# A change to a kernel

A Trainium2 kernel in raw Bass. Each change is traced through the code before it is run; then its result is given, and at the end why.

## The inputs

From the reference program:

~~~python
kernel_name = 'mk_decoder_preln_d1_seqx_r2_efd7c8'
~~~

The reference program's inputs, by name, type and shape:

~~~text
x: float32 [4, 1024, 512]
ctx_1024: float32 [4, 1024, 512]
L0_attn_Wq: float32 [512, 512]
L0_attn_bq: float32 [512]
L0_attn_Wk: float32 [512, 512]
L0_attn_bk: float32 [512]
L0_attn_Wv: float32 [512, 512]
L0_attn_bv: float32 [512]
L0_attn_Wf: float32 [512, 512]
L0_attn_bf: float32 [512]
L0_xattn_Wq_w: float32 [512, 512]
L0_xattn_Wq_b: float32 [512]
L0_xattn_Wk_w: float32 [512, 512]
L0_xattn_Wk_b: float32 [512]
L0_xattn_Wv_w: float32 [512, 512]
L0_xattn_Wv_b: float32 [512]
L0_xattn_Wo_w: float32 [512, 512]
L0_xattn_Wo_b: float32 [512]
L0_xattn_pos_emb: float32 [32, 64]
L0_ffn_ln_g: float32 [512]
L0_ffn_ln_b: float32 [512]
L0_ffn_bn_g: float32 [512]
L0_ffn_bn_b: float32 [512]
L0_ffn_bn_mean: float32 [512]
L0_ffn_bn_var: float32 [512]
L0_ffn_Wr: float32 [512, 8]
L0_ffn_br: float32 [8]
L0_ffn_W_down: float32 [8, 512, 64]
L0_ffn_b_down: float32 [8, 64]
L0_ffn_W_up: float32 [8, 64, 512]
L0_ffn_b_up: float32 [8, 512]
~~~

## The kernel

This version passes the check below. Parts that the changes do not touch are left out, as marked.

~~~python
from contextlib import ExitStack
import concourse.bass as bass
from concourse import mybir
F32 = mybir.dt.float32
U32 = mybir.dt.uint32
ALU = mybir.AluOpType
ACT = mybir.ActivationFunctionType
AX = mybir.AxisListType
B, SEQ, D = 4, 1024, 512
ROWS = B * SEQ
ROW_TILES = ROWS // 128
KT = D // 128
HEADS, DH = 16, 32
A_HEADS = B * HEADS
A_SCALE = 8.0
E, H = 8, 64
N_LOADS = 15
EPS = 1e-5
D_HEAD = DH
NPOS = 64
QT = 128
QUAD = 4 * QT
WIDTH = 14
EIGHTS = 1.5 * 2.0 ** 26
GATE_ORDER = [4, 3, 2, 1, 0, 5, 6, 7]
GATE_SLOT = [3, 2, 1, 0, 4, 5, 6, 7]
CHAIN = [(2, 3), (1, 2), (0, 1), (4, 0), (6, 5), (7, 6)]
BENDS = [(0, 4, 0, -4.0, -1.0, 7), (0, 3, 4, -6.0, -1.0, 6), (0, 2, 7, -8.0, -1.0, 5), (0, 1, 9, -10.0, -1.0, 4),
         (5, 3, 10, 0.0, 1.0, 9), (6, 2, 13, -2.0, 1.0, 10), (7, 1, 15, -4.0, 1.0, 11)]
SCALE = 1.0 / float(DH) ** 0.5
def allocators(nc, ctx):
    sems = []
    def sb(name, shape, dt=F32):
        return ctx.enter_context(nc.sbuf_tensor(name, shape, dt))
    def ps(name, shape, dt=F32):
        return ctx.enter_context(nc.psum_tensor(name, shape, dt))
    def sem(name, at_first=0):
        sems.append((ctx.enter_context(nc.semaphore(name)), at_first))
        return sems[-1][0]
    return sb, ps, sem, sems
def open_block(nc, ctx, sems):
    def clear():
        for s, _ in sems:
            nc.gpsimd.sem_clear(s)
        nc.all_engine_barrier()
    for s, at_first in sems:
        if at_first:
            nc.gpsimd.sem_inc(s, at_first)
    nc.all_engine_barrier()
    ctx.callback(clear)
    return ctx.enter_context(nc.Block())
def slots(sem, name, at_first=1):
    return [sem(f"{name}{x}", at_first) for x in range(2)]
def dma_slots(sem, name):
    return slots(sem, name, 16)
def norm_buffers(sb, sem, name):
    t = {n: [sb(f"{name}_{n}{x}", [128, m]) for x in range(2)] for n, m in (("stats", 6), ("mv", 2), ("std", 1), ("rstd", 1))}
    for n in ("s_stats", "s_mv", "s_var", "s_std", "s_rstd"):
        t[n] = slots(sem, f"{name}_{n}")
    t["s_held"] = sem(f"{name}_held")
    return t
def norm_measure(nc, dve, t, x, j, rows):
    nc.vector.bn_stats(t["stats"][x][:, :], rows).then_inc(t["s_stats"][x], 1)
    dve.wait_ge(t["s_stats"][x], j + 2)
    dve.sem_inc(t["s_held"], 1)
    nc.vector.bn_aggr(t["mv"][x][:, :], t["stats"][x][:, :]).then_inc(t["s_mv"][x], 1)
    dve.wait_ge(t["s_mv"][x], j + 2)
    nc.vector.tensor_scalar(t["mv"][x][:, 1:2], t["mv"][x][:, 1:2], EPS, None, ALU.add).then_inc(t["s_var"][x], 1)
def norm_root(nc, act, t, x, j):
    act.wait_ge(t["s_var"][x], j + 2)
    nc.scalar.activation(t["std"][x][:, :], t["mv"][x][:, 1:2], ACT.Sqrt).then_inc(t["s_std"][x], 1)
def norm_scale(nc, dve, t, x, j, out, rows):
    dve.wait_ge(t["s_std"][x], j + 2)
    nc.vector.reciprocal(t["rstd"][x][:, :], t["std"][x][:, :]).then_inc(t["s_rstd"][x], 1)
    dve.wait_ge(t["s_rstd"][x], j + 2)
    return nc.vector.tensor_scalar(out, rows, t["mv"][x][:, 0:1], t["rstd"][x][:, 0:1], ALU.subtract, ALU.mult)
def build_memory_projections(nc, ctx_t, wk_t, bk, wv_t, bv, k_heads, v_heads):
    with ExitStack() as ctx:
# ... lines 79 to 90 left out
        GROUPS = 16
# ... lines 92 to 141 left out
        def drain(eng, copy, scaled, mine):
            with eng.Fori(0, B) as b:
                for g in mine:
                    n = g % 4
                    eng.wait_ge(s_acc[n], 4 * b + g // 4 + 1)
                    eng.wait_ge(s_out[n], 16 * (4 * b + g // 4 + 1))
                    if g < 8:
                        ins = scaled(out_sb[n][:, :].rearrange("p (i j) -> p i j", i=8), acc[n][:, :].rearrange("p (j i) -> p i j", i=8))
                    else:
                        ins = copy(out_sb[n][:, :], acc[n][:, :])
                    ins.then_inc(s_sb[n], 1)
        @block.vector
        def _(dve):
            nc.vector.memset(ones[:, :], 1.0).then_inc(s_ones, 1)
            drain(dve, nc.vector.tensor_copy, lambda o, a: nc.vector.tensor_scalar(o, a, SCALE, None, ALU.mult), range(0, GROUPS, 2))
        @block.scalar
        def _(act):
            drain(act, nc.scalar.copy, lambda o, a: nc.scalar.activation(o, a, ACT.Copy, scale=SCALE), range(1, GROUPS, 2))
        @block.gpsimd
        def _(pool):
            pass
def row_tile(a, j, x):
    return a[bass.ds((2 * j + x) * 128, 128), :]
def build_self_projections(nc, x_rows, wq, bq, wk, bk, wv, bv, xn_rows, q_heads, k_heads, v_heads, ident_dram):
    with ExitStack() as ctx:
# ... lines 167 to 180 left out
        norm = norm_buffers(sb, sem, "s_n")
# ... lines 182 to 209 left out
        def _(dve):
            nc.vector.memset(ones[:, :], 1.0).then_inc(s_ones, 1)
            with dve.Fori(0, ROW_TILES // 2) as j:
# ... lines 213 to 215 left out
                for x in range(2):
                    dve.wait_ge(s_xnout[x], 16 * (j + 1))
                    dve.wait_ge(s_turn[x], j + 1)
                    norm_scale(nc, dve, norm, x, j, xn[x][:, :], xt[x][:, :]).then_inc(s_xn[x], 1)
                for x in range(2):
                    dve.wait_ge(s_mm[x], j + 2)
# ... lines 222 to 280 left out
        def _(pool):
            pass
def build_self_attention(nc, q_heads, k_heads, v_heads, ctx_rows, ident_dram):
    with ExitStack() as ctx:
# ... lines 285 to 302 left out
        s_score, s_exp, s_pv, s_taken, s_turned, s_rden, s_norm = (
            sem(f"a_s{n}") for n in ("score", "exp", "pv", "taken", "turned", "rden", "norm"))
        s_out = slots(sem, "a_out", 0)
        block = open_block(nc, ctx, sems)
        last = A_HEADS - 1
        EARLY = {1: 2, 2: 2, 3: 2, 4: 1, 5: 1}
        def heads(eng, step):
            step(0, 0)
            with eng.Fori(0, A_HEADS // 2 - 2) as j:
                step(2 * j + 1, 1)
                step(2 * j + 2, 0)
            step(last - 2, 1)
            step(last - 1, 0)
            step(last, 1)
        def first(i, n=1):
            return isinstance(i, int) and i < n
        def final(i, n=1):
            return isinstance(i, int) and i > last - n
        @block.sync
        def _(sp):
            sp.dma_start(ident[:, :], ident_dram).then_inc(s_const, 16)
            def load(i, s):
                if not first(i, 2):
                    sp.wait_ge(s_score, 8 * i - 8)
                for dst, src in ((qs[s], q_heads), (ks[s], k_heads)):
                    for at in (0, 64):
                        sp.dma_start(dst[at:at + DH, :], src[bass.ds(i, 1)].rearrange("a d t -> (a d) t")).then_inc(s_qk[s], 16)
                if not first(i, 2):
                    sp.wait_ge(s_pv, 8 * i - 8)
                sp.dma_start(vs[s][:, :, 0:DH], v_heads[bass.ds(i, 1)].rearrange("a p c d -> (a p) c d")).then_inc(s_v[s], 16)
            def row(i, s):
                sp.wait_ge(s_neg, i + 1)
                for n in range(2):
                    dst = qs[s][64 * n + DH:64 * n + DH + 1, n * 512:(n + 1) * 512]
                    sp.dma_start(dst.rearrange("a (q t) -> a q t", t=8), negmax[s][n * 64:(n + 1) * 64, :]).then_inc(s_row, 16)
            def send(i, s):
                sp.wait_ge(s_norm, i + 1)
                for half in range(2):
                    dst = ctx_rows[bass.ds(i * 64, 64), :].rearrange("r (t h d) -> r t h d", t=8, h=2)
                    sp.dma_start(dst[:, :, half, :], o_sb[s][half * 64:(half + 1) * 64, :, :]).then_inc(s_out[s], 16)
            def step(i, s):
                if not first(i):
                    send(i - 1, 1 - s)
                if not final(i):
                    row(i + 1, 1 - s)
                if not final(i, 2):
                    load(i + 2, s)
# ... lines 350 to 358 left out
        def _(pe):
            pe.wait_ge(s_const, 16)
            def peak(i, s, t):
                if t == 0:
                    pe.wait_ge(s_qk[s], 64 * (i // 2 + 1))
                if not (first(i) and t == 0):
                    pe.wait_ge(s_max, 8 * i + t)
                for n in range(2):
                    at = 64 * n
                    mm = nc.tensor.matmul(peak_ps[:, n, :], qs[s][at:at + DH, t:SEQ:8], ks[s][at:at + DH, n * 512:(n + 1) * 512],
                                          start=True, stop=True)
                mm.then_inc(s_peak, 1)
            def score(i, s, c):
                if c == 0:
                    pe.wait_ge(s_row, 32 * (i + 1))
                if not (first(i) and c == 0):
                    pe.wait_ge(s_exp, 8 * i + c)
                for n in range(2):
                    at, to = 64 * n, 64 * n + DH + 1
                    mm = nc.tensor.matmul(turned_ps[:, n, :], ks[s][at:to, c * 128:(c + 1) * 128], qs[s][at:to, n * 512:(n + 1) * 512],
                                          start=True, stop=True)
                mm.then_inc(s_score, 1)
            def values(i, s, c):
                pe.wait_ge(s_exp, 8 * i + c + 1)
                if c == 0:
                    pe.wait_ge(s_v[s], 16 * (i // 2 + 1))
                    if not first(i):
                        pe.wait_ge(s_taken, i)
                for n in range(2):
                    mm = nc.tensor.matmul(out_ps[:, n, :], vs[s][:, c, :], probs[c % 2][:, n * 512:(n + 1) * 512],
                                          start=(c == 0), stop=(c == 7))
                mm.then_inc(s_pv, 1)
            def turn_out(i):
                pe.wait_ge(s_taken, i + 1)
                if not first(i):
                    pe.wait_ge(s_norm, i)
                for t in range(8):
                    mm = nc.tensor.matmul(outT_ps[:, t, 0:DH + 1], outT[:, t * QT:(t + 1) * QT], ident[0:DH + 1, 0:DH + 1],
                                          start=True, stop=True)
                mm.then_inc(s_turned, 1)
            def step(i, s):
                t = 0
                for c in range(8):
                    score(i, s, c)
                    ahead = 0 if final(i) else EARLY.get(c, 0)
                    if c == 0 and not first(i):
                        values(i - 1, 1 - s, 7)
                    if c == 2 and not first(i):
                        turn_out(i - 1)
                    if ahead:
                        peak(i + 1, 1 - s, t)
                        t += 1
                    if c:
                        values(i, s, c - 1)
                    if ahead == 2:
                        peak(i + 1, 1 - s, t)
                        t += 1
# ... lines 416 to 421 left out
        def _(dve):
# ... lines 423 to 426 left out
            def top(i, s, t):
                dve.wait_ge(s_peak, 8 * i + t + 1)
                nc.vector.tensor_reduce(rowmax[s][:, t:t + 1], peak_ps[:, :, :], AX.XY, ALU.max).then_inc(s_max, 1)
            def negate(i, s):
                dve.wait_ge(s_max, 8 * i + 8)
                if not first(i, 2):
                    dve.wait_ge(s_row, 32 * (i - 1))
                nc.vector.tensor_scalar(negmax[s][:, :], rowmax[s][:, :], -1.0, None, ALU.mult).then_inc(s_neg, 1)
            def take(i):
                dve.wait_ge(s_pv, 8 * i + 8)
                if not first(i):
                    dve.wait_ge(s_turned, i)
                nc.vector.tensor_copy(outT[:, :], out_ps[0:DH + 1, :, :].rearrange("p a b -> p (a b)")).then_inc(s_taken, 1)
            def norm(i, s):
                dve.wait_ge(s_turned, i + 1)
                if not first(i):
                    dve.wait_ge(s_norm, i)
                nc.vector.reciprocal(rden[:, :], outT_ps[:, :, DH]).then_inc(s_rden, 1)
                dve.wait_ge(s_rden, i + 1)
                if not first(i, 2):
                    dve.wait_ge(s_out[s], 32 * (i // 2))
                nc.vector.tensor_tensor(o_sb[s][:, :, :], outT_ps[:, :, 0:DH], rden[:, :].unsqueeze(2).to_broadcast([128, 8, DH]),
                                        ALU.mult).then_inc(s_norm, 1)
            def step(i, s):
                if not first(i):
                    take(i - 1)
                if not final(i):
                    for t in range(4):
                        top(i + 1, 1 - s, t)
                if not first(i):
                    norm(i - 1, 1 - s)
                if not final(i):
                    for t in range(4, 8):
                        top(i + 1, 1 - s, t)
                    negate(i + 1, 1 - s)
# ... lines 462 to 468 left out
        def _(act):
            def expo(i, c):
                act.wait_ge(s_score, 8 * i + c + 1)
                if not first(8 * i + c if isinstance(i, int) else i, 2):
                    act.wait_ge(s_pv, 8 * i + c - 1)
                nc.scalar.activation(probs[c % 2][:, :], turned_ps[:, :, :].rearrange("p a b -> p (a b)"), ACT.Exp,
                                     scale=A_SCALE).then_inc(s_exp, 1)
            def step(i, s):
                for c in range(8):
                    expo(i, c)
            heads(act, step)
        @block.gpsimd
        def _(pool):
            pass
# ... lines 483 to 600 left out
        def _(pool):
            pass
def build_cope_attention(nc, q_heads, k_heads, v_heads, pos_emb, digit_rows, table_rows, reach, ident_dram):
    with ExitStack() as ctx:
        sb, ps, sem, sems = allocators(nc, ctx)
        ident, neg_ident = sb("c_ident", [128, 128]), sb("c_negident", [128, 128])
        before, upto = sb("c_before", [128, 128]), sb("c_upto", [128, 128])
# ... lines 608 to 636 left out
        soft_ps = ps("c_softps", [128, 512])
# ... lines 638 to 644 left out
        s_tablesb, s_gate, s_lift, s_anchorsb, s_over, s_base, s_exp, s_norm = (
            sem(f"c_s{n}") for n in ("tablesb", "gate", "lift", "anchorsb", "over", "base", "exp", "norm"))
# ... lines 647 to 651 left out
        last = quads_in_all - 1
        PRODUCTS, LINKS = 2 + len(BENDS), len(CHAIN)
        def quads(eng, step):
            step(0, 0)
            with eng.Fori(0, last // 2 - 1) as j:
                step(2 * j + 1, 1)
                step(2 * j + 2, 0)
            step(last - 2, 1)
            step(last - 1, 0)
            step(last, 1)
        def final(i, n=1):
            return isinstance(i, int) and i > last - n
        def after(eng, s, count):
            if not (isinstance(count, int) and count <= 0):
                eng.wait_ge(s, count)
        def columns(i, t):
            return place[i][:, :, t * QT:(t + 1) * QT]
        def picked(m, keys=None):
            a = pick_ps[:, :, m, :]
            if keys is None:
                return a
            return a.unsqueeze(1).to_broadcast([128, keys, 4, 32])
        def split(a):
            return a.rearrange("p k (b r) -> p k b r", r=32)
        @block.sync
        def _(sp):
            sp.dma_start(ident[:, :], ident_dram).then_inc(s_const, 16)
            sp.dma_start(emb[:, 8:8 + NPOS], pos_emb).then_inc(s_const, 16)
            def load_a(i, s):
                head = i // 2
                after(sp, s_gateps, 8 * i)
                sp.dma_start(q_a[0:D_HEAD, :], q_heads[bass.ds(head, 1), :, s * QUAD:(s + 1) * QUAD]
                             .rearrange("a d t -> (a d) t")).then_inc(s_qka, 16)
                sp.dma_start(k_a[0:D_HEAD, :], k_heads[bass.ds(head, 1)].rearrange("a d t -> (a d) t")).then_inc(s_qka, 16)
            def load_b(i, s):
                head = i // 2
                after(sp, s_logit, 4 * i - 4)
                for at in (0, 64):
                    sp.dma_start(q_b[s][at:at + D_HEAD, :], q_heads[bass.ds(head, 1), :, s * QUAD:(s + 1) * QUAD]
                                 .rearrange("a d t -> (a d) t")).then_inc(s_qkb[s], 16)
                    sp.dma_start(k_b[s][at:at + D_HEAD, :], k_heads[bass.ds(head, 1)].rearrange("a d t -> (a d) t")).then_inc(s_qkb[s], 16)
                after(sp, s_pv, 4 * i - 4)
                sp.dma_start(v[s][:, :, 0:D_HEAD], v_heads[bass.ds(head, 1)].rearrange("a p c d -> (a p) c d")).then_inc(s_v[s], 16)
            def send_tables(i, s):
                for n in range(2):
                    sp.wait_ge(s_tablesb, 2 * i + n + 1)
                    sp.dma_start(table_rows[s, n * 128:(n + 1) * 128, :], table_sb[n][:, :]).then_inc(s_tablerows, 16)
            def load_table(i, s):
                after(sp, s_pickps, 4 * i - 4)
                sp.sem_inc(s_tablefree, 1)
                sp.wait_ge(s_tablerows, 32 * (i + 1))
                src = table_rows[s].rearrange("(m a) (l x) -> l a m x", a=16, l=8)
                for l in range(8):
                    sp.dma_start(table[s][l * 16:(l + 1) * 16, l, :, :], src[l, :, 0:WIDTH, :]).then_inc(s_tableload, 16)
            def send_digits(i, s):
                sp.wait_ge(s_anchorsb, i + 1)
                sp.dma_start(digit_rows[s].rearrange("t p j -> p t j"), anchor_rows[:, :].rearrange("p (t j) -> p t j", t=4))\
                    .then_inc(s_digitrows, 16)
            def load_hot(i, s, t):
                x = t % 2
                after(sp, s_pickps, 4 * i + t - 1)
                if t == 0:
                    sp.sem_inc(s_hotfree, 1)
                    sp.wait_ge(s_digitrows, 16 * (i + 1))
                src = digit_rows[s, t].rearrange("(l h) j -> l (h j)", l=8).unsqueeze(1).to_broadcast([8, 16, 2048])
                sp.dma_start(hot[x][:, :, :], src).then_inc(s_hotload[x], 16)
            def step(i, s):
                load_hot(i, s, 2)
                if not final(i):
                    load_b(i + 1, 1 - s)
                load_hot(i, s, 3)
                if not final(i, 2):
                    load_a(i + 2, s)
                if not final(i):
                    send_digits(i + 1, 1 - s)
                    load_hot(i + 1, 1 - s, 0)
                    load_hot(i + 1, 1 - s, 1)
                if not final(i, 2):
                    send_tables(i + 2, s)
                    load_table(i + 2, s)
            sp.wait_ge(s_init, 6)
            load_a(0, 0)
            load_b(0, 0)
            send_tables(0, 0)
            load_a(1, 1)
            send_digits(0, 0)
            load_hot(0, 0, 0)
            load_hot(0, 0, 1)
            load_table(0, 0)
            send_tables(1, 1)
            load_table(1, 1)
            quads(sp, step)
        @block.tensor
        def _(pe):
# ... lines 746 to 752 left out
            def tables(i, n):
                if n == 0:
                    pe.wait_ge(s_qka, 32 * (i + 1))
                    after(pe, s_anchorsb, i)
                else:
                    pe.wait_ge(s_tablesb, 2 * i + 1)
                nc.tensor.matmul(gate_ps[:, :], knots[:, 8 * n:8 * n + 8, :].rearrange("p m a -> p (m a)"), q_a[:, :],
                                 start=True, stop=True).then_inc(s_tableps, 1)
            def gates(i, n):
                if n == 0:
                    pe.wait_ge(s_tablesb, 2 * i + 2)
                else:
                    pe.wait_ge(s_gate, 8 * i + n)
                key = GATE_ORDER[n]
                nc.tensor.matmul(gate_ps[:, :], k_a[:, key * 128:(key + 1) * 128], q_a[:, :], start=True, stop=True).then_inc(s_gateps, 1)
            def places(i, s):
                pe.wait_ge(s_gate, 8 * i + 8)
                pe.wait_ge(s_chain, LINKS * (i + 1))
                nc.tensor.matmul(gate_ps[:, :], before[:, :], place[s][:, 7, :], start=True, stop=False)
                nc.tensor.matmul(gate_ps[:, :], upto[:, :], place[s][:, 4, :], start=False, stop=True).then_inc(s_placeps, 1)
            def turn_anchor(i):
                pe.wait_ge(s_near, i + 1)
                pe.wait_ge(s_anchor, i + 1)
                for t in range(4):
                    mm = nc.tensor.matmul(gate_ps[:, t * QT:(t + 1) * QT],
                                          anchor[:, t * QT:(t + 1) * QT], ident[:, :],
                                          start=True, stop=True)
                mm.then_inc(s_anchorps, 1)
            def pick(i, s, t, turn=None):
                n = 4 * i + t
                pe.wait_ge(s_hot, n + 1)
                if t == 0:
                    pe.wait_ge(s_tableload, 128 * (i + 1))
                after(pe, s_prod, PRODUCTS * n)
                for h in range(16):
                    if h == 8 and turn is not None:
                        turn_anchor(turn)
                    for g in range(4):
                        rows, lanes = slice(32 * g, 32 * g + 32), slice(2 * g, 2 * g + 2)
                        mm = nc.tensor.matmul(pick_ps[:, g, 0:WIDTH, h:32:16], hot[t % 2][rows, h, :],
                                              table[s][rows, lanes, :, t * 16 + h].rearrange("p l m -> p m l"),
                                              start=True, stop=True)
                mm.then_inc(s_pickps, 1)
            def logits(i, s, t):
                n = 4 * i + t
                if t == 0:
                    pe.wait_ge(s_qkb[s], 64 * (i // 2 + 1))
                after(pe, s_less, n)
                for key in (0, 4, 1, 5, 2, 6, 3, 7):
                    at = 64 * (key // 4)
                    mm = nc.tensor.matmul(score_ps[:, key, :], k_b[s][at:at + D_HEAD, key * 128:(key + 1) * 128],
                                          q_b[s][at:at + D_HEAD, t * QT:(t + 1) * QT], start=(key % 4 == 0), stop=False)
                mm.then_inc(s_logit, 1)
            def add_cope(n, x):
                pe.wait_ge(s_add, (PRODUCTS - 1) * (n + 1))
                for half in range(2):
                    mm = nc.tensor.matmul(score_ps[:, 4 * half:4 * half + 4, :], ident[:, :], total[x][:, 4 * half:4 * half + 4, :],
                                          start=False, stop=True)
                mm.then_inc(s_scored, 1)
            def turn_peak(n, x):
                pe.wait_ge(s_peak, n + 1)
                after(pe, s_norm, n)
                nc.tensor.matmul(soft_ps[:, 0:128], peak[x][:, :], ident[:, :], start=True, stop=False)
                nc.tensor.matmul(soft_ps[:, 0:128], start_at[x][:, :], ident[:, :], start=False, stop=True).then_inc(s_peakps, 1)
            def bases(n, x):
                pe.wait_ge(s_rowmax, n + 1)
                nc.tensor.matmul(soft_ps[:, 128:256], ident[:, :], start_at[x][:, :], start=True, stop=False)
                nc.tensor.matmul(soft_ps[:, 128:256], rowmax[x][:, 0:1].to_broadcast([128, 128]), neg_ident[:, :],
                                 start=False, stop=True).then_inc(s_baseps, 1)
            def values(n, x, s, i=None):
                pe.wait_ge(s_exp, n + 1)
                if i is not None:
                    pe.wait_ge(s_v[s], 16 * (i // 2 + 1))
                for key in range(8):
                    mm = nc.tensor.matmul(soft_ps[:, 256:256 + D_HEAD + 1], probs[x][:, key, :], v[s][:, key, :],
                                          start=(key == 0), stop=(key == 7))
                mm.then_inc(s_pv, 1)
            def pieces(i, t, at):
                if t == 0 and at < 5 and not final(i):
                    gates(i + 1, at)
                elif t == 1 and at < 3 and not final(i):
                    gates(i + 1, at + 5)
                elif t == 3 and at < 2 and not final(i, 2):
                    tables(i + 2, at)
            def step(i, s):
                for t in range(4):
                    n, x = 4 * i + t, t % 2
                    behind = not (isinstance(n, int) and n == 0)
                    ahead = not final(i)
                    if behind:
                        add_cope(n - 1, 1 - x)
                    if ahead:
                        pieces(i, t, 0)
                    if behind:
                        turn_peak(n - 1, 1 - x)
                    if ahead:
                        pieces(i, t, 1)
                    if behind:
                        bases(n - 1, 1 - x)
                    if ahead:
                        pieces(i, t, 2)
                        if t == 2:
                            places(i + 1, 1 - s)
                    logits(i, s, t)
                    if ahead:
                        pieces(i, t, 3)
                    if behind:
                        if t == 0:
                            values(n - 1, 1 - x, 1 - s)
                        elif t == 1:
                            values(n - 1, 1 - x, s, i)
                        else:
                            values(n - 1, 1 - x, s)
                    if ahead:
                        pieces(i, t, 4)
                    if t < 3:
                        pick(i, s, t + 1, i + 1 if t == 2 and ahead else None)
                    elif ahead:
                        pick(i + 1, 1 - s, 0)
                    if ahead:
                        pieces(i, t, 5)
            for n in range(2):
                tables(0, n)
            for n in range(8):
                gates(0, n)
            places(0, 0)
            turn_anchor(0)
            for n in range(2):
                tables(1, n)
            pick(0, 0, 0)
            quads(pe, step)
            add_cope(4 * last + 3, 1)
            turn_peak(4 * last + 3, 1)
            bases(4 * last + 3, 1)
            values(4 * last + 3, 1, 1)
        @block.scalar
        def _(act):
            act.wait_ge(s_init, 6)
            def keep_table(i, n):
                act.wait_ge(s_tableps, 2 * i + n + 1)
                after(act, s_tablerows, 32 * i)
                nc.scalar.activation(table_sb[n][:, :].rearrange("p (l t h) -> p l t h", l=8, t=4),
                                     gate_ps[:, :].rearrange("p (t l h) -> p l t h", t=4, l=8), ACT.Copy).then_inc(s_tablesb, 1)
            def gate(i, s, n):
                act.wait_ge(s_gateps, 8 * i + n + 1)
                nc.scalar.activation(place[s][:, GATE_SLOT[n], :], gate_ps[:, :], ACT.Tanh, scale=0.5).then_inc(s_gate, 1)
            def lift(i, s, n):
                act.wait_ge(s_gate, 8 * i + 4 * n + 4)
                a = place[s][:, 4 * n:4 * n + 4, :]
                nc.scalar.activation(a, a, ACT.Identity, bias=ones[:, 0:1]).then_inc(s_lift, 1)
            def keep_anchor(i):
                act.wait_ge(s_anchorps, i + 1)
                after(act, s_digitrows, 16 * i)
                nc.scalar.activation(anchor_rows[:, :], gate_ps[:, :], ACT.Copy).then_inc(s_anchorsb, 1)
            def past(i, s, t):
                n, x = 4 * i + t, t % 2
                act.wait_ge(s_placed, 4 * i + 2 * (t // 2) + 2)
                after(act, s_add, (PRODUCTS - 1) * (n - 1))
                for k, (key, keys, at, knot, sign, _) in enumerate(BENDS):
                    ins = nc.scalar.activation(over[x][:, at:at + keys, :], place[s][:, key:key + keys, t * QT:(t + 1) * QT], ACT.Relu,
                                               scale=sign, bias=thresholds[:, k:k + 1])
                ins.then_inc(s_over, 1)
            def keep_base(n, x):
                act.wait_ge(s_baseps, n + 1)
                nc.scalar.activation(base[x][:, :], soft_ps[:, 128:256], ACT.Copy).then_inc(s_base, 1)
            def expo(n, x):
                act.wait_ge(s_less, n + 1)
                nc.scalar.activation(probs[x][:, :, :], probs[x][:, :, :], ACT.Exp).then_inc(s_exp, 1)
            def norm(i, s, t):
                n, x = 4 * i + t, t % 2
                act.wait_ge(s_rden, n + 1)
                after(act, s_out[x], 16 * (2 * i + t // 2))
                nc.scalar.activation(o_sb[x][:, :], soft_ps[:, 256:256 + D_HEAD], ACT.Copy, scale=rden[x][:, :]).then_inc(s_norm, 1)
                act.wait_ge(s_norm, n + 1)
                act.dma_start(reach(i, s, t), o_sb[x][:, :]).then_inc(s_out[x], 16)
            def step(i, s):
                ahead = not final(i)
                for t in range(4):
                    n, x = 4 * i + t, t % 2
                    behind = not (isinstance(n, int) and n == 0)
                    def aside(at):
                        if t == 0 and at < 5 and ahead:
                            gate(i + 1, 1 - s, at)
                        elif t == 1 and at < 3 and ahead:
                            gate(i + 1, 1 - s, at + 5)
                        elif t == 3 and at < 2 and not final(i, 2):
                            keep_table(i + 2, at)
                    aside(0)
                    aside(1)
                    if behind:
                        keep_base(n - 1, 1 - x)
                    aside(2)
                    if behind:
                        expo(n - 1, 1 - x)
                    if t == 1 and ahead:
                        lift(i + 1, 1 - s, 1)
                    aside(3)
                    aside(4)
                    if t == 0 and ahead:
                        lift(i + 1, 1 - s, 0)
                    if t < 3:
                        past(i, s, t + 1)
                    elif ahead:
                        past(i + 1, 1 - s, 0)
                    if t == 2 and ahead:
                        keep_anchor(i + 1)
                    if behind:
                        if t:
                            norm(i, s, t - 1)
                        else:
                            norm(i - 1, 1 - s, 3)
            for n in range(2):
                keep_table(0, n)
            for n in range(8):
                gate(0, 0, n)
                if n % 4 == 3:
                    lift(0, 0, n // 4)
            keep_anchor(0)
            for n in range(2):
                keep_table(1, n)
            past(0, 0, 0)
            quads(act, step)
            keep_base(4 * last + 3, 1)
            expo(4 * last + 3, 1)
            norm(last, 1, 3)
            for x in range(2):
                act.wait_ge(s_out[x], 16 * 2 * quads_in_all)
        @block.vector
        def _(dve):
            for a in (q_a, k_a):
                nc.vector.memset(a[:, :], 0.0)
            for s in range(2):
# ... lines 985 to 1010 left out
            def near(i, s):
                dve.wait_ge(s_placeps, i + 1)
                nc.vector.tensor_scalar(gate_ps[:, :], gate_ps[:, :], 2.0 * NPOS + 6.0, -4.0, ALU.min, ALU.add).then_inc(s_edge, 1)
                dve.wait_ge(s_edge, 4 * i + 4)
                after(dve, s_anchorps, i)
                nc.vector.tensor_scalar(rounded[:, :], gate_ps[:, :], 2.0 * NPOS - 6.0, EIGHTS, ALU.min, ALU.add).then_inc(s_edge, 1)
                dve.wait_ge(s_edge, 4 * i + 5)
                nc.vector.tensor_scalar(anchor[:, :], rounded[:, :], EIGHTS, None, ALU.subtract).then_inc(s_anchor, 1)
                nc.vector.scalar_tensor_tensor(out=gate_ps[:, :], in0=rounded[:, :], scalar=EIGHTS, in1=gate_ps[:, :],
                                               op0=ALU.subtract, op1=ALU.subtract).then_inc(s_edge, 1)
                dve.wait_ge(s_edge, 4 * i + 6)
                nc.vector.tensor_scalar(upper[s][:, :], gate_ps[:, :], 0.0, None, ALU.is_le).then_inc(s_edge, 1)
                dve.wait_ge(s_edge, 4 * i + 7)
                nc.vector.scalar_tensor_tensor(out=place[s][:, 4, :], in0=upper[s][:, :], scalar=-4.0, in1=gate_ps[:, :],
                                               op0=ALU.mult, op1=ALU.subtract).then_inc(s_near, 1)
            def compare(n, x, count):
                dve.wait_ge(s_hotload[x], 16 * count)
                nc.vector.tensor_scalar(hot[x][:, :, :], hot[x][:, :, :], digit[:, :], None, ALU.is_equal).then_inc(s_hot, 1)
            def mux(i, s, t):
                n, x = 4 * i + t, t % 2
                dve.wait_ge(s_pickps, n + 1)
                dve.sem_inc(s_held, 1)
                far = upper[s][:, t * QT:(t + 1) * QT].bitcast(U32).rearrange("p (b r) -> p b r", r=32)
                for at, width in ((0, 2), (4, 8)):
                    ins = nc.vector.copy_predicated(pick_ps[:, :, at:at + width, :], far.unsqueeze(2).to_broadcast([128, 4, width, 32]),
                                                    pick_ps[:, :, at + 2:at + 2 + width, :])
                ins.then_inc(s_muxed, 1)
                dve.wait_ge(s_muxed, n + 1)
                nc.vector.tensor_copy(start_at[x][:, :].rearrange("p (b r) -> p b r", r=32), picked(0)).then_inc(s_start, 1)
            def product(i, s, t, k):
                n, x = 4 * i + t, t % 2
                here = split(place[s][:, :, t * QT:(t + 1) * QT])
                if k == 0:
                    dve.wait_ge(s_placed, 4 * i + 2 * (t // 2) + 2)
                    nc.vector.tensor_tensor(split(total[x][:, :, :]), here, picked(1, 8), ALU.mult).then_inc(s_prod, 1)
                elif k == 1:
                    for b in range(4):
                        ins = nc.vector.scalar_tensor_tensor(
                            out=middle[x][:, :, b * 32:(b + 1) * 32], in0=here[:, :, b, :], scalar=-2.0,
                            in1=pick_ps[:, b, 8, :].unsqueeze(1).to_broadcast([128, 8, 32]), op0=ALU.max, op1=ALU.mult)
                    ins.then_inc(s_prod, 1)
                else:
                    if k == 2:
                        dve.wait_ge(s_over, n + 1)
                    _, keys, at, _, _, col = BENDS[k - 2]
                    a = split(over[x][:, at:at + keys, :])
                    nc.vector.tensor_tensor(a, a, picked(col, keys), ALU.mult).then_inc(s_prod, 1)
            def top(n, x):
                dve.wait_ge(s_scored, n + 1)
                nc.vector.tensor_reduce(peak[x][:, :], score_ps[:, :, :].rearrange("p k q -> p q k"), AX.X, ALU.max).then_inc(s_peak, 1)
            def top_row(n, x):
                dve.wait_ge(s_peakps, n + 1)
                nc.vector.tensor_reduce(rowmax[x][:, :], soft_ps[:, 0:128], AX.X, ALU.max).then_inc(s_rowmax, 1)
            def less(n, x):
                dve.wait_ge(s_base, n + 1)
                nc.vector.tensor_tensor(probs[x][:, :, :], score_ps[:, :, :], base[x][:, :].unsqueeze(1).to_broadcast([128, 8, QT]),
                                        ALU.add).then_inc(s_less, 1)
            def recip(n, x):
                dve.wait_ge(s_pv, n + 1)
                nc.vector.reciprocal(rden[x][:, :], soft_ps[:, 256 + D_HEAD:256 + D_HEAD + 1]).then_inc(s_rden, 1)
            def step(i, s):
                ahead = not final(i)
                for t in range(4):
                    n, x = 4 * i + t, t % 2
                    behind = not (isinstance(n, int) and n == 0)
                    mux(i, s, t)
                    if behind:
                        top(n - 1, 1 - x)
                    product(i, s, t, 0)
                    if behind:
                        top_row(n - 1, 1 - x)
                    product(i, s, t, 1)
                    if behind:
                        less(n - 1, 1 - x)
                    for k in range(2, 5):
                        product(i, s, t, k)
                    if t < 3:
                        compare(n + 1, 1 - x, 2 * i + (t + 1) // 2 + 1)
                    elif ahead:
                        compare(n + 1, 1 - x, 2 * i + 3)
                    for k in range(5, PRODUCTS):
                        product(i, s, t, k)
                    if t == 2 and ahead:
                        near(i + 1, 1 - s)
                    if behind:
                        recip(n - 1, 1 - x)
            near(0, 0)
            compare(0, 0, 1)
            quads(dve, step)
            n = 4 * last + 3
            top(n, 1)
            top_row(n, 1)
            less(n, 1)
            recip(n, 1)
        @block.gpsimd
        def _(pool):
            nc.gpsimd.iota(digit_row[:, :], pattern=[[0, 8], [8, 16]], base=0, channel_multiplier=0,
                           allow_small_or_imprecise_dtypes=True).then_inc(s_digitrow, 1)
            pool.wait_ge(s_init, 1)
            nc.gpsimd.affine_select(before[:, :], ones[:, :], [[1, 128]], ALU.is_gt, 0.0, base=0, channel_multiplier=-1)\
# ... lines 1111 to 1113 left out
            def link(i, s, k):
                slot, prev = CHAIN[k]
                pool.wait_ge(s_lift, 2 * i + (1 if k < 3 else 2))
                after(pool, s_chain, LINKS * i + k)
                nc.gpsimd.tensor_tensor(place[s][:, slot, :], place[s][:, slot, :], place[s][:, prev, :], ALU.add).then_inc(s_chain, 1)
            def spread(i, s, p):
                if p == 0:
                    pool.wait_ge(s_near, i + 1)
                    pool.wait_ge(s_chain, LINKS * (i + 1))
                cols = slice(p * 256, (p + 1) * 256)
                for at, keys, op in ((0, 4, ALU.subtract), (5, 3, ALU.add)):
                    a = place[s][:, at:at + keys, cols]
                    nc.gpsimd.tensor_tensor(a, place[s][:, 4:5, cols].to_broadcast([128, keys, 256]), a, op).then_inc(s_placed, 1)
            def gather_up(i, t):
                n, x = 4 * i + t, t % 2
                for k in range(PRODUCTS - 1):
                    pool.wait_ge(s_prod, PRODUCTS * n + k + 2)
                    after(pool, s_add, (PRODUCTS - 1) * n + k)
                    if k == 0:
                        a, b = total[x][:, :, :], middle[x][:, :, :]
                    else:
                        key, keys, at, _, _, _ = BENDS[k - 1]
                        a, b = total[x][:, key:key + keys, :], over[x][:, at:at + keys, :]
                    nc.gpsimd.tensor_tensor(a, a, b, ALU.add).then_inc(s_add, 1)
            def step(i, s):
                ahead = not final(i)
                for t in range(4):
                    if t == 0:
                        spread(i, s, 1)
                    if t == 1 and ahead:
                        for k in range(3):
                            link(i + 1, 1 - s, k)
                    if t == 2 and ahead:
                        for k in range(3, LINKS):
                            link(i + 1, 1 - s, k)
                    if t == 3 and ahead:
                        spread(i + 1, 1 - s, 0)
                    gather_up(i, t)
# ... lines 1152 to 1155 left out
def build_cross_output(nc, att_rows, x1_rows, wo_t, bo, ln_g, ln_b, x2_rows, z_t, z_sums, ident_dram):
    with ExitStack() as ctx:
# ... lines 1158 to 1172 left out
        PER = ROW_TILES // B // 2
# ... lines 1174 to 1276 left out
        def _(pool):
            pass
def build_experts(nc, z_sums, bn_g, bn_b, bn_mean, bn_var, wr, br, w_down, b_down, w_up, b_up, z_t, x2_rows, out_rows, ident_dram):
    with ExitStack() as ctx:
# ... lines 1281 to 1289 left out
        logits, mx, negmx, ex, total, pick = (sb(f"e_{n}", [B, m]) for n, m in (
            ("logits", E), ("mx", 1), ("negmx", 1), ("ex", E), ("total", 1), ("pick", 2 * E + 1)))
# ... lines 1292 to 1309 left out
        HALVES = SEQ // 512
# ... lines 1311 to 1341 left out
        def _(pool):
            nc.gpsimd.iota(order[:, :], pattern=[[-1, E]], base=E, channel_multiplier=0,
                           allow_small_or_imprecise_dtypes=True).then_inc(s_order, 1)
        steps = {}
        @block.vector
        def _(dve):
            done = [0]
            def finished(name=None):
                done[0] += 1
                if name:
                    steps[name] = done[0]
                dve.wait_ge(s_dve, done[0])
# ... lines 1354 to 1372 left out
            dve.wait_ge(s_pe, 2)
            nc.vector.tensor_copy(logits[:, :], misc_ps[0:B, 0:E]).then_inc(s_dve, 1)
            finished()
            nc.vector.tensor_reduce(mx[:, :], logits[:, :], AX.X, ALU.max).then_inc(s_dve, 1)
            finished()
            nc.vector.tensor_scalar(negmx[:, :], mx[:, :], -1.0, None, ALU.mult).then_inc(s_dve, 1)
            finished("negmx")
            dve.wait_ge(s_order, 1)
            nc.vector.tensor_scalar(pick[:, 0:E], logits[:, :], mx[:, 0:1], None, ALU.is_equal).then_inc(s_dve, 1)
            finished()
            nc.vector.tensor_tensor(pick[:, 0:E], pick[:, 0:E], order[:, :], ALU.mult).then_inc(s_dve, 1)
# ... lines 1384 to 1424 left out
        def _(act):
            act.wait_ge(s_dve, steps["var"])
            nc.scalar.activation(rstd[:, :], rstd[:, :], ACT.Sqrt).then_inc(s_act, 1)
            act.wait_ge(s_dve, steps["negmx"])
            nc.scalar.activation(ex[:, :], logits[:, :], ACT.Exp, bias=negmx[:, :], accum_out=total[:, :]).then_inc(s_act, 1)
            for b in range(B):
                act.wait_ge(s_dve, steps[f"weights{b}"])
                for n in range(HALVES):
                    act.wait_ge(s_h[n], b + 1)
                    if b:
                        act.wait_ge(s_y[3], 2 * (b - 1) + n + 1)
                    nc.scalar.activation(h_sb[n][:, :], h_ps[n][0:H, :], ACT.Relu, bias=bd_b[:, b:b + 1]).then_inc(s_hsb[n], 1)
        @block.tensor
        def _(pe):
# ... lines 1439 to 1444 left out
            mm.then_inc(s_pe, 1)
            pe.wait_ge(s_dve, steps["norm"])
            for k in range(KT):
                nc.tensor.matmul(misc_ps[0:B, 0:E], norm_col[:, k, :], wr_sb[:, k, :], start=(k == 0), stop=False)
# ... lines 1449 to 1469 left out
def build_decoder_layer(nc, a):
    def scratch(name, shape):
        return nc.dram_tensor(name, shape, F32).ap()
# ... lines 1473 to 1479 left out
    def cross_place(i, s, t):
        head = i // 2
        row = (head // HEADS) * SEQ + (s * 4 + t) * QT
        return att_rows[bass.ds(row, QT), bass.ds((head % HEADS) * DH, DH)]
# ... lines 1484 to 1510 left out
def kernel(**inputs):
    import concourse.bacc as bacc
    from concourse.bass_utils import run_bass_kernel_spmd
    nc = bacc.Bacc("TRN2", target_bir_lowering=False, num_devices=1)
    given = lay_out(inputs)
    arrays = {f"in_{k}": v for k, v in given.items()}
    aps = {k: nc.dram_tensor(f"in_{k}", v.shape, mybir.dt.from_np(v.dtype), kind="ExternalInput").ap() for k, v in given.items()}
    aps["out"] = nc.dram_tensor("out_0", (B, SEQ, D), F32, kind="ExternalOutput").ap()
    build_decoder_layer(nc, aps)
    r = run_bass_kernel_spmd(nc, [arrays], core_ids=[0])
    return r.results[0]["out_0"]
~~~

## The check

Each version is built for the chip and then run in the instruction-level simulator with its race detector on. The run must end, and the outputs must be finite and agree with the reference within bounds. A version can fail by a data race, a semaphore race, a deadlock, NaN or inf, wrong values, a read of memory that it has not written, or a refusal by the build. The simulator fills memory that was never written with NaN and refuses most reads of bytes that still belong to an earlier tile.

## Change 1, to the kernel above

~~~diff
--- before.py
+++ after.py
@@ -690,6 +690,8 @@
                     sp.dma_start(q_b[s][at:at + D_HEAD, :], q_heads[bass.ds(head, 1), :, s * QUAD:(s + 1) * QUAD]
                                  .rearrange("a d t -> (a d) t")).then_inc(s_qkb[s], 16)
                     sp.dma_start(k_b[s][at:at + D_HEAD, :], k_heads[bass.ds(head, 1)].rearrange("a d t -> (a d) t")).then_inc(s_qkb[s], 16)
+            def load_v(i, s):
+                head = i // 2
                 after(sp, s_pv, 4 * i - 4)
                 sp.dma_start(v[s][:, :, 0:D_HEAD], v_heads[bass.ds(head, 1)].rearrange("a p c d -> (a p) c d")).then_inc(s_v[s], 16)
             def send_tables(i, s):
@@ -720,6 +722,8 @@
                 if not final(i):
                     load_b(i + 1, 1 - s)
                 load_hot(i, s, 3)
+                if not final(i):
+                    load_v(i + 1, 1 - s)
                 if not final(i, 2):
                     load_a(i + 2, s)
                 if not final(i):
@@ -732,6 +736,7 @@
             sp.wait_ge(s_init, 6)
             load_a(0, 0)
             load_b(0, 0)
+            load_v(0, 0)
             send_tables(0, 0)
             load_a(1, 1)
             send_digits(0, 0)
@@ -827,50 +832,45 @@
                     mm = nc.tensor.matmul(soft_ps[:, 256:256 + D_HEAD + 1], probs[x][:, key, :], v[s][:, key, :],
                                           start=(key == 0), stop=(key == 7))
                 mm.then_inc(s_pv, 1)
-            def pieces(i, t, at):
-                if t == 0 and at < 5 and not final(i):
-                    gates(i + 1, at)
-                elif t == 1 and at < 3 and not final(i):
-                    gates(i + 1, at + 5)
+            def piece(i, t, at):
+                if t < 2 and at < 4 and not final(i):
+                    gates(i + 1, 4 * t + at)
                 elif t == 3 and at < 2 and not final(i, 2):
                     tables(i + 2, at)
             def step(i, s):
+                ahead = not final(i)
                 for t in range(4):
                     n, x = 4 * i + t, t % 2
-                    behind = not (isinstance(n, int) and n == 0)
-                    ahead = not final(i)
-                    if behind:
+                    one = not (isinstance(n, int) and n < 1)
+                    two = not (isinstance(n, int) and n < 2)
+                    if one:
+                        if t:
+                            logits(i, s, t - 1)
+                        else:
+                            logits(i - 1, 1 - s, 3)
+                    if two:
+                        if t < 2:
+                            values(n - 2, x, 1 - s)
+                        elif t == 2:
+                            values(n - 2, x, s, i)
+                        else:
+                            values(n - 2, x, s)
+                    if one:
                         add_cope(n - 1, 1 - x)
-                    if ahead:
-                        pieces(i, t, 0)
-                    if behind:
+                    piece(i, t, 0)
+                    if one:
                         turn_peak(n - 1, 1 - x)
-                    if ahead:
-                        pieces(i, t, 1)
-                    if behind:
+                    piece(i, t, 1)
+                    if one:
                         bases(n - 1, 1 - x)
-                    if ahead:
-                        pieces(i, t, 2)
-                        if t == 2:
-                            places(i + 1, 1 - s)
-                    logits(i, s, t)
-                    if ahead:
-                        pieces(i, t, 3)
-                    if behind:
-                        if t == 0:
-                            values(n - 1, 1 - x, 1 - s)
-                        elif t == 1:
-                            values(n - 1, 1 - x, s, i)
-                        else:
-                            values(n - 1, 1 - x, s)
-                    if ahead:
-                        pieces(i, t, 4)
+                    piece(i, t, 2)
+                    piece(i, t, 3)
+                    if t == 2 and ahead:
+                        places(i + 1, 1 - s)
                     if t < 3:
                         pick(i, s, t + 1, i + 1 if t == 2 and ahead else None)
                     elif ahead:
                         pick(i + 1, 1 - s, 0)
-                    if ahead:
-                        pieces(i, t, 5)
             for n in range(2):
                 tables(0, n)
             for n in range(8):
@@ -881,6 +881,8 @@
                 tables(1, n)
             pick(0, 0, 0)
             quads(pe, step)
+            logits(last, 1, 3)
+            values(4 * last + 2, 0, 1)
             add_cope(4 * last + 3, 1)
             turn_peak(4 * last + 3, 1)
             bases(4 * last + 3, 1)
@@ -929,38 +931,34 @@
                 ahead = not final(i)
                 for t in range(4):
                     n, x = 4 * i + t, t % 2
-                    behind = not (isinstance(n, int) and n == 0)
+                    one = not (isinstance(n, int) and n < 1)
+                    two = not (isinstance(n, int) and n < 2)
                     def aside(at):
-                        if t == 0 and at < 5 and ahead:
-                            gate(i + 1, 1 - s, at)
-                        elif t == 1 and at < 3 and ahead:
-                            gate(i + 1, 1 - s, at + 5)
+                        if t < 2 and ahead:
+                            gate(i + 1, 1 - s, 4 * t + at)
                         elif t == 3 and at < 2 and not final(i, 2):
                             keep_table(i + 2, at)
+                    if two:
+                        if t > 1:
+                            norm(i, s, t - 2)
+                        else:
+                            norm(i - 1, 1 - s, t + 2)
                     aside(0)
                     aside(1)
-                    if behind:
+                    if one:
                         keep_base(n - 1, 1 - x)
                     aside(2)
-                    if behind:
+                    aside(3)
+                    if one:
                         expo(n - 1, 1 - x)
-                    if t == 1 and ahead:
-                        lift(i + 1, 1 - s, 1)
-                    aside(3)
-                    aside(4)
-                    if t == 0 and ahead:
-                        lift(i + 1, 1 - s, 0)
+                    if t == 2 and ahead:
+                        keep_anchor(i + 1)
                     if t < 3:
                         past(i, s, t + 1)
                     elif ahead:
                         past(i + 1, 1 - s, 0)
-                    if t == 2 and ahead:
-                        keep_anchor(i + 1)
-                    if behind:
-                        if t:
-                            norm(i, s, t - 1)
-                        else:
-                            norm(i - 1, 1 - s, 3)
+                    if t < 2 and ahead:
+                        lift(i + 1, 1 - s, t)
             for n in range(2):
                 keep_table(0, n)
             for n in range(8):
@@ -972,6 +970,7 @@
                 keep_table(1, n)
             past(0, 0, 0)
             quads(act, step)
+            norm(last, 1, 2)
             keep_base(4 * last + 3, 1)
             expo(4 * last + 3, 1)
             norm(last, 1, 3)
@@ -1072,32 +1071,38 @@
                 ahead = not final(i)
                 for t in range(4):
                     n, x = 4 * i + t, t % 2
-                    behind = not (isinstance(n, int) and n == 0)
+                    one = not (isinstance(n, int) and n < 1)
+                    two = not (isinstance(n, int) and n < 2)
                     mux(i, s, t)
-                    if behind:
+                    for k in range(2):
+                        product(i, s, t, k)
+                    if two:
+                        recip(n - 2, x)
+                    product(i, s, t, 2)
+                    if one:
                         top(n - 1, 1 - x)
-                    product(i, s, t, 0)
-                    if behind:
+                    for k in range(3, 5):
+                        product(i, s, t, k)
+                    if one:
                         top_row(n - 1, 1 - x)
-                    product(i, s, t, 1)
-                    if behind:
-                        less(n - 1, 1 - x)
-                    for k in range(2, 5):
-                        product(i, s, t, k)
-                    if t < 3:
-                        compare(n + 1, 1 - x, 2 * i + (t + 1) // 2 + 1)
-                    elif ahead:
-                        compare(n + 1, 1 - x, 2 * i + 3)
                     for k in range(5, PRODUCTS):
                         product(i, s, t, k)
-                    if t == 2 and ahead:
+                    if t == 3 and ahead:
+                        compare(4 * i + 4, 0, 2 * i + 3)
+                    if one:
+                        less(n - 1, 1 - x)
+                    if t < 2:
+                        compare(n + 2, x, 2 * i + 2)
+                    elif t == 2 and ahead:
                         near(i + 1, 1 - s)
-                    if behind:
-                        recip(n - 1, 1 - x)
+                    elif t == 3 and ahead:
+                        compare(4 * i + 5, 1, 2 * i + 3)
             near(0, 0)
             compare(0, 0, 1)
+            compare(1, 1, 1)
             quads(dve, step)
             n = 4 * last + 3
+            recip(n - 1, 0)
             top(n, 1)
             top_row(n, 1)
             less(n, 1)
~~~

### Trace

1. Hunks, all in `build_cope_attention` (n = 4i + t, x = t % 2).
- Sync: the `v[s]` load becomes `load_v`, with `after(sp, s_pv, 4*i-4)`.
- Sync step: `load_v(i+1)` follows `load_hot(i, s, 3)`; the prologue gains `load_v(0, 0)`.
- PE step: the order becomes logits(n-1), values(n-2), add_cope(n-1), gate, turn_peak(n-1), gate, bases(n-1), gate, gate, places (t=2), pick(n+1). Touches `score_ps`, `soft_ps`, `gate_ps`, `pick_ps`.
- PE tail: `logits(last,1,3)` and `values(4*last+2,0,1)` are added.
- ACT step: norm(n-2), gates, keep_base(n-1), expo(n-1), keep_anchor (t=2), past(n+1), lift (t<2). The tail gains `norm(last,1,2)`.
- - DVE step: mux, products 0-1, recip(n-2), product 2, top, products 3-4, top_row, products 5-8, compare(4i+4) at t=3, less, then compare or near. The prologue gains `compare(1,1,1)`, the tail `recip(n-1,0)`.

2. Operands. No buffer is added, and the only new name is `load_v`. Instructions keep their operands. `aside` is called with at 0..3, so 4t+at covers gates 0..7. Allocations (608-636), DVE init (985-1010) and the Pool prologue (1152-1155) are left out.

3. Do the compares come in order, with the right counts? The order is 0, 1, then step i gives 4i+2, 4i+3, 4i+4, 4i+5, so `s_hot >= n+1` still means compare n. The load for tile n is number n//2+1 on its slot: 2i+2 for tiles 4i+2 and 4i+3, 2i+3 for 4i+4 and 4i+5, and 1 for tile 1. All match. `load_hot` for tile m waits `s_pickps >= m-1`, which is pick(m-2), the last reader of `hot[x]`.

4. Can compare(n+2) at the end of step n cycle with sync?
- compare(4i+2) needs `load_hot(i,2)`, which needs pick(4i), already awaited by mux(4i).
- compare(4i+3) needs `load_hot(i,3)`, behind `load_b(i+1)`, which waits `s_logit >= 4i`. That is logits(4i-1), first in PE step 4i. `load_hot(i,3)` itself needs pick(4i+1), at the end of PE step 4i.
- `load_v(i+1)` waits `s_pv >= 4i`, values(4i-1), now in PE step 4i+1. It needs expo(4i-1) from ACT step 4i and nothing later on sync. This value also covers the last read of `v[1-s]`.
- compare(4i+4) in DVE step 4i+3 needs `load_hot(i+1,0)`: pick(4i+2), `send_digits(i+1)`, keep_anchor(i+1) in ACT step 4i+2, and turn_anchor inside pick(4i+3). That needs near(i+1) in DVE step 4i+2, after `places` in PE step 4i+2.
- `places` needs `s_chain >= 6(i+2)`. Links 3-5 in Pool step t=2 need lift(i+1,1) at the end of ACT step 4i+1. Every edge points backward.

5. The per-tile chain. PE logits(n-1) waits less(n-2). values(n-2) waits expo(n-2). add_cope(n-1) waits gather_up(n-1). DVE recip(n-2) waits values(n-2), ACT norm(n-2) waits recip, and turn_peak(n-1) waits `s_norm >= n-1` and top(n-1). product(n,2) waits past(n) from ACT step n-1. For i=0: step 0 holds only gates and pick(1); step 1 runs logits(0) with `s_qkb[0] >= 64`; step 2 runs values(0) with `s_v[0] >= 16`. At t=3, tables(i+2,0) waits `load_a(i+2)`, which waits `s_gateps >= 8i+16`, reached in PE step 4i+1. Tail with N = 4·last+3: logits(N), values(N-1), recip(N-1), norm(N-1), turn_peak(N), then bases, keep_base, less, expo, values, recip and norm of N. The chain completes without a cycle.

6. `soft_ps` is [128, 512] fp32, one 2 KiB bank. The Trainium skill, "PSUM — Partial Sum Buffer", states that two engines on one bank and quadrant collide even on disjoint columns, so its users must be serial. values(n-2) → recip (`s_pv`) → norm (`s_rden`) → turn_peak(n-1) (`s_norm`) → top_row (`s_peakps`) → bases (`s_rowmax`) → keep_base (`s_baseps`) → less (`s_base`) → expo (`s_less`) → values(n-1) (`s_exp`). Each link has a wait. Each accumulation group closes before the next `start=True`.

7. `score_ps`: logits(n-1) after less(n-2), then add_cope, top (`s_scored`) and less, all ordered. `gate_ps`: gates(i+1,0) waits `s_tablesb >= 2i+4`; later gates wait `s_gate`; `places` waits all eight gates; turn_anchor waits `s_near`; tables waits `s_anchorsb`. No overlap is left there.

8. Does a slot get rewritten while tile n-2 still reads it? `total[x]` and `start_at[x]` for tile n are written after mux(n), which waits pick(n). Pick(n) ends PE step n-1, after add_cope(n-2) and bases(n-2); "TensorE: Matmul & The Clock Gate" states that matmuls complete in program order. `middle[x]` is read by gather_up(n-2), which add_cope(n-2) awaited. `over[x]` is guarded by `s_add >= 8(n-1)`. `probs[x]`: less(n) follows keep_base(n) and bases(n), which are behind values(n-2). `rden[x]`: recip(n) follows values(n), issued after the `s_norm` wait for norm(n-1). `pick_ps` is guarded by `s_prod >= 9n`.

9. `place[1-s]` is a buffer with no direct wait. The readers of quad i-1 are past(4i-1) on ACT and products 0-1 of tile 4i-1 on DVE.
- DVE reads: ACT waits `s_gateps >= 8(i+1)+1`. PE issued that gate after add_cope(4i-1), which waits `s_add >= 8·4i`. gather_up(4i-1) waited `s_prod` through product 8, which needed `s_over >= 4i`. Both readers are finished. The norm wait ahead of it adds nothing harmful.
- lift(i+1,0) waits `s_gate >= 8(i+1)+4` and lift(i+1,1) waits `+8`. Slots 3,2,1,0 and 4..7 match `GATE_SLOT`.
- `places` reads slot 4, which the chain covers through `s_chain`.
- past(i+1,0) at t=3 waits `s_placed` from spread(i+1,0), which waits near(i+1).

10. `upper[1-s]`: near(i+1) rewrites it at the end of DVE step 4i+2, and its last reader was mux(4i-1), followed by the `s_muxed` wait. `anchor_rows`: keep_anchor waits `s_digitrows >= 16(i+1)`. `q_b[1-s]`: `load_b(i+1)` waits `s_logit >= 4i`, which is logits(4i-1), the last reader. `table` and `digit_rows` waits are unchanged and follow the picks.

11. Semaphore races. In this kernel, on the DMA semaphores `s_qka`, `s_tablerows`, `s_digitrows`, `s_hotload` and `s_v` each new batch is ordered after the earlier wait. The next load on `s_hotload[x]` waits pick(m), which waits `s_hot` from compare m, behind its wait. `load_v(i+2)` on `s_v[s]` waits values(4i+3), after the wait in values(4i). `load_b(i+2)` waits logits(4i+3), after the wait in logits(4i). `load_a(i+2)` follows the gates, which follow the `s_qka` wait in tables(i+1,0). `s_out[x]`: norm(n) waits 16·(n//2) before its DMA, and the totals are unchanged, four norms per quad.

12. Forecast. Every per-tile function still runs once for each n, in increasing order, with the tails completing N-1 and N. No cycle, unordered access or bank overlap turned up. The riskiest access is gate(i+1,0) overwriting `place[1-s]`, closed by `pe.wait_ge(s_add, (PRODUCTS - 1) * (n + 1))` in add_cope ahead of the gate matmul. The residual risk is an ordering that holds only through PE program order. The version is expected to pass.

Verdict before the run: it passes the check (chance of passing: 80 in 100).

### Result

The version passed the check. It also gave the right result on a Trainium2 chip.

## Why change 1 passed

A near version failed with a data race:

~~~text
PsumBankConflict: PSUM bank conflict (core 0): PE WRITE(c_softps) and the earlier Activation READ(c_softps) both use PSUM bank 7, partitions 0-31, and nothing orders them: the earlier instruction is Activation instruction #945 and engine PE is only synchronized with Activation instructions through #943.
Prior Instruction I-5638 : ACT Activation wait:S[c_srden]>=1 out=[dt.float32@c_o0_set:[[32, 128], [1, 32]]] in=[dt.float32@c_softps_set+256:[[512, 128], [1, 32]], 0, dt.float32@c_rden0_set:[[1, 128], [1, 1]], 0] func=ActivationFunctionType.Copy  update:S[c_snorm]++1
[cut]
~~~

From that version to this one:

~~~diff
--- before.py
+++ after.py
@@ -817,4 +817,5 @@
             def turn_peak(n, x):
                 pe.wait_ge(s_peak, n + 1)
+                after(pe, s_norm, n)
                 nc.tensor.matmul(soft_ps[:, 0:128], peak[x][:, :], ident[:, :], start=True, stop=False)
                 nc.tensor.matmul(soft_ps[:, 0:128], start_at[x][:, :], ident[:, :], start=False, stop=True).then_inc(s_peakps, 1)
@@ -826,5 +827,4 @@
             def values(n, x, s, i=None):
                 pe.wait_ge(s_exp, n + 1)
-                after(pe, s_norm, n)
                 if i is not None:
                     pe.wait_ge(s_v[s], 16 * (i // 2 + 1))
~~~

The change pushes `values`, `recip` and `norm` two tiles behind, and in PE step n `turn_peak(n - 1)` is, as before the change, the next PE write to `soft_ps` after `values(n - 2)` and, without a wait, could meet ACT's read of it in `norm(n - 2)`. `soft_ps` is `[128, 512]` fp32, 2 KiB per partition, one bank. The deciding rule is in the Trainium skill, "PSUM — Partial Sum Buffer": two engines on one bank and quadrant collide even on disjoint columns, here 0:128 against 256:288.

The line that holds it is `after(pe, s_norm, n)` in `turn_peak`: tile n waits until norm(n-1) has finished.

The near version has that wait in `values`. There values(n) waits for norm(n-1), but turn_peak(1) in step 2 waits only for `s_peak`. The message names the prior instruction, I-5638: the Copy waiting `c_srden>=1`, reading `c_softps_set+256` into `c_o0_set`, which is norm(0). The PE write is cut from the message; it is likely turn_peak(1), the next PE write to that bank. `s_peak` does not cover it: `top(1)` follows `recip(0)` on DVE, which norm(0) also waits for, but nothing puts norm(0) ahead of `top(1)`. The near version on a chip: not run.

The trace in hindsight. Step 6 decided it: "norm (`s_rden`) → turn_peak(n-1) (`s_norm`)" is the link the near version lacks; step 5 gave its value, `s_norm >= n-1`. The counts in steps 3, 4, 9 and 11 recount correctly. Step 2 is false in calling `load_v` the only new name: the diff also brings `piece`, `one` and `two`, which does not touch the verdict. Step 12 ranked `place[1-s]` riskiest; the near run points at `soft_ps`. Step 4's `s_chain >= 6(i+2)` and step 5's run of i=0 rest on the left-out Pool prologue; step 6's single bank rests on the printed `ps("c_softps", [128, 512])`, and the message confirms it as bank 7. The pass and the chip result leave the program-order doubt of step 12 without an observed fault.

To carry over. When pipeline stages that share one PSUM bank are shifted by a tile, list the bank's users in the new order and check that the first PE write after each ACT or DVE read waits on that reader's semaphore, or on one that proves that read finished, even where the columns differ.
